# Smaller hot-table lookup plan (two hot fields in the two middle blocks, none in the last), with the pair schedule derived from each block's first pair

A Trainium2 kernel in raw Bass, reviewed for correctness before it was run.

## The reference

~~~python
import numpy as np
import jax
import jax.numpy as jnp
def _softmax(x, axis=-1):
    return jax.nn.softmax(x, axis=axis)
def _gelu(x):
    return jax.nn.gelu(x, approximate=True)
def _silu(x):
    return jax.nn.silu(x)
def _sigmoid(x):
    return jax.nn.sigmoid(x)
def _layernorm(x, axis=-1, eps=1e-05):
    m = jnp.mean(x, axis=axis, keepdims=True)
    v = jnp.var(x, axis=axis, keepdims=True)
    return (x - m) / jnp.sqrt(v + eps)
def _scatter_add(tgt, idx, src, axis=0):
    return tgt.at[idx].add(src)
def _segment_sum(src, seg, n):
    return jax.ops.segment_sum(src, seg, n)
kernel_name = 'mk_dlrm_tower_d1_rec_r8_2fca9b'
def setup_inputs(seed: int=0):
    np.random.seed(seed)
    _w = jnp.asarray
    def _rec_inputs():
        import jax
        import jax.numpy as jnp
        _tk = jax.random.key(seed)
        dense_ctx = jax.random.normal(jax.random.fold_in(_tk, 190), (512, 16), jnp.float32)
        ids = jnp.stack([jax.random.randint(jax.random.fold_in(_tk, 200 + f), (512,), 0, v, jnp.int32) for f, v in enumerate([12500, 1000, 1000, 1250, 12500, 12500, 12500, 1000, 12500, 1000, 1250, 1250, 1000, 1250, 1000, 1000, 12500, 1250, 12500, 1250, 12500, 1250, 1250, 1000, 1000, 1250, 1250, 1250, 1250, 1250, 1000, 1000])], axis=1)
        tbl_0 = 0.05 * jax.random.normal(jax.random.fold_in(_tk, 500 + 0), (12500, 256), jnp.float32)
        tbl_1 = 0.05 * jax.random.normal(jax.random.fold_in(_tk, 500 + 1), (1000, 256), jnp.float32)
        tbl_2 = 0.05 * jax.random.normal(jax.random.fold_in(_tk, 500 + 2), (1000, 256), jnp.float32)
        tbl_3 = 0.05 * jax.random.normal(jax.random.fold_in(_tk, 500 + 3), (1250, 256), jnp.float32)
        tbl_4 = 0.05 * jax.random.normal(jax.random.fold_in(_tk, 500 + 4), (12500, 256), jnp.float32)
        tbl_5 = 0.05 * jax.random.normal(jax.random.fold_in(_tk, 500 + 5), (12500, 256), jnp.float32)
        tbl_6 = 0.05 * jax.random.normal(jax.random.fold_in(_tk, 500 + 6), (12500, 256), jnp.float32)
        tbl_7 = 0.05 * jax.random.normal(jax.random.fold_in(_tk, 500 + 7), (1000, 256), jnp.float32)
        tbl_8 = 0.05 * jax.random.normal(jax.random.fold_in(_tk, 500 + 8), (12500, 256), jnp.float32)
        tbl_9 = 0.05 * jax.random.normal(jax.random.fold_in(_tk, 500 + 9), (1000, 256), jnp.float32)
        tbl_10 = 0.05 * jax.random.normal(jax.random.fold_in(_tk, 500 + 10), (1250, 256), jnp.float32)
        tbl_11 = 0.05 * jax.random.normal(jax.random.fold_in(_tk, 500 + 11), (1250, 256), jnp.float32)
        tbl_12 = 0.05 * jax.random.normal(jax.random.fold_in(_tk, 500 + 12), (1000, 256), jnp.float32)
        tbl_13 = 0.05 * jax.random.normal(jax.random.fold_in(_tk, 500 + 13), (1250, 256), jnp.float32)
        tbl_14 = 0.05 * jax.random.normal(jax.random.fold_in(_tk, 500 + 14), (1000, 256), jnp.float32)
        tbl_15 = 0.05 * jax.random.normal(jax.random.fold_in(_tk, 500 + 15), (1000, 256), jnp.float32)
        tbl_16 = 0.05 * jax.random.normal(jax.random.fold_in(_tk, 500 + 16), (12500, 256), jnp.float32)
        tbl_17 = 0.05 * jax.random.normal(jax.random.fold_in(_tk, 500 + 17), (1250, 256), jnp.float32)
        tbl_18 = 0.05 * jax.random.normal(jax.random.fold_in(_tk, 500 + 18), (12500, 256), jnp.float32)
        tbl_19 = 0.05 * jax.random.normal(jax.random.fold_in(_tk, 500 + 19), (1250, 256), jnp.float32)
        tbl_20 = 0.05 * jax.random.normal(jax.random.fold_in(_tk, 500 + 20), (12500, 256), jnp.float32)
        tbl_21 = 0.05 * jax.random.normal(jax.random.fold_in(_tk, 500 + 21), (1250, 256), jnp.float32)
        tbl_22 = 0.05 * jax.random.normal(jax.random.fold_in(_tk, 500 + 22), (1250, 256), jnp.float32)
        tbl_23 = 0.05 * jax.random.normal(jax.random.fold_in(_tk, 500 + 23), (1000, 256), jnp.float32)
        tbl_24 = 0.05 * jax.random.normal(jax.random.fold_in(_tk, 500 + 24), (1000, 256), jnp.float32)
        tbl_25 = 0.05 * jax.random.normal(jax.random.fold_in(_tk, 500 + 25), (1250, 256), jnp.float32)
        tbl_26 = 0.05 * jax.random.normal(jax.random.fold_in(_tk, 500 + 26), (1250, 256), jnp.float32)
        tbl_27 = 0.05 * jax.random.normal(jax.random.fold_in(_tk, 500 + 27), (1250, 256), jnp.float32)
        tbl_28 = 0.05 * jax.random.normal(jax.random.fold_in(_tk, 500 + 28), (1250, 256), jnp.float32)
        tbl_29 = 0.05 * jax.random.normal(jax.random.fold_in(_tk, 500 + 29), (1250, 256), jnp.float32)
        tbl_30 = 0.05 * jax.random.normal(jax.random.fold_in(_tk, 500 + 30), (1000, 256), jnp.float32)
        tbl_31 = 0.05 * jax.random.normal(jax.random.fold_in(_tk, 500 + 31), (1000, 256), jnp.float32)
        _rk = jax.random.fold_in(_tk, 7)
        W_top1 = 0.0441942 * jax.random.normal(jax.random.fold_in(_tk, 801), (512, 512), jnp.float32)
        W_top2 = 0.0441942 * jax.random.normal(jax.random.fold_in(_tk, 802), (512, 256), jnp.float32)
        W_top3 = 0.0625 * jax.random.normal(jax.random.fold_in(_tk, 803), (256, 1), jnp.float32)
        b_top1 = jnp.zeros((512,), jnp.float32)
        b_top2 = jnp.zeros((256,), jnp.float32)
        return (dense_ctx, ids, tbl_0, tbl_1, tbl_2, tbl_3, tbl_4, tbl_5, tbl_6, tbl_7, tbl_8, tbl_9, tbl_10, tbl_11, tbl_12, tbl_13, tbl_14, tbl_15, tbl_16, tbl_17, tbl_18, tbl_19, tbl_20, tbl_21, tbl_22, tbl_23, tbl_24, tbl_25, tbl_26, tbl_27, tbl_28, tbl_29, tbl_30, tbl_31, W_top1, b_top1, W_top2, b_top2, W_top3)
    dense_ctx, ids, tbl_0, tbl_1, tbl_2, tbl_3, tbl_4, tbl_5, tbl_6, tbl_7, tbl_8, tbl_9, tbl_10, tbl_11, tbl_12, tbl_13, tbl_14, tbl_15, tbl_16, tbl_17, tbl_18, tbl_19, tbl_20, tbl_21, tbl_22, tbl_23, tbl_24, tbl_25, tbl_26, tbl_27, tbl_28, tbl_29, tbl_30, tbl_31, W_top1, b_top1, W_top2, b_top2, W_top3 = _rec_inputs()
    def _L0_rec_setup():
        import jax, jax.numpy as jnp
        import numpy as np
        B, N, D = (1024, 32, 256)
        key = jax.random.key(seed)
        x = jax.random.normal(key, (B, N, D), dtype=jnp.float32)
        return {'x': x}
    _L0_rec_all = _L0_rec_setup()
    _L0_rec_in = {k: v for k, v in _L0_rec_all.items() if k in ()}
    del _L0_rec_all
    return {'dense_ctx': dense_ctx, 'ids': ids, 'tbl_0': tbl_0, 'tbl_1': tbl_1, 'tbl_2': tbl_2, 'tbl_3': tbl_3, 'tbl_4': tbl_4, 'tbl_5': tbl_5, 'tbl_6': tbl_6, 'tbl_7': tbl_7, 'tbl_8': tbl_8, 'tbl_9': tbl_9, 'tbl_10': tbl_10, 'tbl_11': tbl_11, 'tbl_12': tbl_12, 'tbl_13': tbl_13, 'tbl_14': tbl_14, 'tbl_15': tbl_15, 'tbl_16': tbl_16, 'tbl_17': tbl_17, 'tbl_18': tbl_18, 'tbl_19': tbl_19, 'tbl_20': tbl_20, 'tbl_21': tbl_21, 'tbl_22': tbl_22, 'tbl_23': tbl_23, 'tbl_24': tbl_24, 'tbl_25': tbl_25, 'tbl_26': tbl_26, 'tbl_27': tbl_27, 'tbl_28': tbl_28, 'tbl_29': tbl_29, 'tbl_30': tbl_30, 'tbl_31': tbl_31, 'W_top1': W_top1, 'b_top1': b_top1, 'W_top2': W_top2, 'b_top2': b_top2, 'W_top3': W_top3}
def reference(dense_ctx, ids, tbl_0, tbl_1, tbl_2, tbl_3, tbl_4, tbl_5, tbl_6, tbl_7, tbl_8, tbl_9, tbl_10, tbl_11, tbl_12, tbl_13, tbl_14, tbl_15, tbl_16, tbl_17, tbl_18, tbl_19, tbl_20, tbl_21, tbl_22, tbl_23, tbl_24, tbl_25, tbl_26, tbl_27, tbl_28, tbl_29, tbl_30, tbl_31, W_top1, b_top1, W_top2, b_top2, W_top3):
    import jax
    import jax.numpy as jnp
    def _L0_rec_ref(x):
        import jax, jax.numpy as jnp
        import numpy as np
        B, N, D = (1024, 32, 256)
        b, n, d = x.shape
        iu, ju = jnp.triu_indices(n, k=1)
        dots = jnp.einsum('bnd,bmd->bnm', x, x)
        return dots[:, iu, ju]
    e = jnp.stack([tbl_0[ids[:, 0]], tbl_1[ids[:, 1]], tbl_2[ids[:, 2]], tbl_3[ids[:, 3]], tbl_4[ids[:, 4]], tbl_5[ids[:, 5]], tbl_6[ids[:, 6]], tbl_7[ids[:, 7]], tbl_8[ids[:, 8]], tbl_9[ids[:, 9]], tbl_10[ids[:, 10]], tbl_11[ids[:, 11]], tbl_12[ids[:, 12]], tbl_13[ids[:, 13]], tbl_14[ids[:, 14]], tbl_15[ids[:, 15]], tbl_16[ids[:, 16]], tbl_17[ids[:, 17]], tbl_18[ids[:, 18]], tbl_19[ids[:, 19]], tbl_20[ids[:, 20]], tbl_21[ids[:, 21]], tbl_22[ids[:, 22]], tbl_23[ids[:, 23]], tbl_24[ids[:, 24]], tbl_25[ids[:, 25]], tbl_26[ids[:, 26]], tbl_27[ids[:, 27]], tbl_28[ids[:, 28]], tbl_29[ids[:, 29]], tbl_30[ids[:, 30]], tbl_31[ids[:, 31]]], axis=1)
    z = _L0_rec_ref(e)
    z = z.reshape(z.shape[0], -1)
    h = jnp.concatenate([z, dense_ctx], axis=1)
    h = jnp.maximum(h @ W_top1 + b_top1, 0.0)
    h = jnp.maximum(h @ W_top2 + b_top2, 0.0)
    y = h @ W_top3
    return y
_drawn_inputs = setup_inputs
def setup_inputs(seed=0):
    import zlib
    import numpy as np
    out = dict(_drawn_inputs(seed))
    spreads = {'b_top1': (0.0, 0.1), 'b_top2': (0.0, 0.1)}
    factors = {}
    for name, (base, spread) in spreads.items():
        noise = np.random.default_rng([zlib.crc32(name.encode()), seed]).standard_normal(out[name].shape)
        drawn = base * np.exp(spread * noise) if base else spread * noise
        out[name] = jnp.asarray(drawn.astype(out[name].dtype))
    for name, factor in factors.items():
        out[name] = (out[name] * factor).astype(out[name].dtype)
    return out
~~~

## The kernel before

This version passed the check below.

Parts that the change does not touch are left out, as marked.

~~~python
from contextlib import ExitStack
import concourse.bass as bass
from concourse import mybir
F32 = mybir.dt.float32
I32 = mybir.dt.int32
U8 = mybir.dt.uint8
ALU = mybir.AluOpType
ACT = mybir.ActivationFunctionType
P = 128
FIELDS = 32
QUADS = P // FIELDS
BATCH = 512
DIM = 256
CHUNKS = DIM // P
GROUPS = BATCH // QUADS
SLOTS = FIELDS // QUADS
H1 = 512
H2 = 256
N1 = H1 // P
N2 = H2 // P
DENSE = 16
ROW_BYTES = DIM * 4
BLOCK = 128
BLOCKS = BATCH // BLOCK
BLOCK_GROUPS = BLOCK // QUADS
HOTS = (0, 4, 4, 2)
HOT = max(HOTS)
HOT_CHUNKS = 8
HOT_BATCH = BATCH - BLOCK
UNIT = tuple((l, b) for b in range(BLOCKS - 1) for l in range(HOT - HOTS[b + 1], HOT))
UNITS = len(UNIT)
UNIT_STEPS = HOT_CHUNKS * CHUNKS
MASKS = 3
COLD = tuple(FIELDS - hot for hot in HOTS)
OWN = tuple(QUADS * cold for cold in COLD)
BLOCK_FETCHES = tuple(BLOCK_GROUPS - hot for hot in HOTS)
FIRST_FETCH = tuple(sum(BLOCK_FETCHES[:b]) for b in range(BLOCKS))
FETCHES = sum(BLOCK_FETCHES)
PAIRS = FETCHES // 2
RING = 10
PARTS = tuple((BLOCK_GROUPS * b + first, BLOCK_GROUPS * b + end) for b in range(BLOCKS)
              for first, end in (((0, 16), (16, 32)) if b < BLOCKS - 2 else
                                 ((0, 16), (16, 24), (24, 32)) if b < BLOCKS - 1 else
                                 ((0, 8), (8, 16), (16, 24), (24, 32))))
SET = 32
SETS = BLOCK // SET
FIRST_SET = len(PARTS) - SETS
HALF = FIELDS // 2
FOURS = HALF // QUADS
PACKED = FOURS + 1
ALONE = ((3, 15, 0), (2, 11, 60))
MOVED = ((1, 7, 20, 0), (0, 3, 24, 1))
DENSE_ALONE = 104
MOVES = len(ALONE) + len(MOVED)
SINGLE = (43, 83, 109)
SP_ROWS = 320
ACT_ROWS = P * len(SINGLE) - SP_ROWS
ACT_ROW_PAIRS = range(10, 42)
LOAD = 32
GATHERED = tuple(n for n in range(FETCHES) if n not in SINGLE)
FIRST_IDLE_PASSES = (26, 36)
WIDE = H2 // QUADS
TAIL = H2 + WIDE
SETS_AT = {52: ("h1", 0), 53: ("turn", 0), 54: ("h2", 0), 55: ("h1", 1), 56: ("turn", 1), 57: ("h2", 1)}
def block_of(fetch):
    return max(b for b in range(BLOCKS) if fetch >= FIRST_FETCH[b])
def group_of(fetch):
    b = block_of(fetch)
    return BLOCK_GROUPS * b + fetch - FIRST_FETCH[b]
def groups_by(pair):
    fetch = 2 * pair + 2
    return group_of(fetch) if fetch < FETCHES else GROUPS
def last_pair(b):
    return (FIRST_FETCH[b] + BLOCK_FETCHES[b]) // 2 - 1
def dots_by_pair():
    at = {}
    for part, (_, end) in enumerate(PARTS[:-1]):
        ready = next(pair for pair in range(PAIRS) if groups_by(pair) >= end)
        if part >= FIRST_SET:
            first, pieces = ready + 1, ((0, 4), (4, 8))
        elif end == BLOCK_GROUPS * (BLOCKS - 1):
            first, pieces = ready + 2, ((0, 8),)
        elif end == BLOCK_GROUPS * (BLOCKS - 1) - 8:
            first, pieces = ready + 2, ((0, 4), (4, 8))
        else:
            first, pieces = ready + 2, ((0, 2), (2, 4), (4, 6), (6, 8))
        for i, piece in enumerate(pieces):
            at.setdefault(first + i, []).append((part, piece))
    return at
DOTS_AT = dots_by_pair()
MOVE_AT = {**{20 + n: ((0, n),) for n in range(MOVES)}, **{34 + n: ((1, n),) for n in range(MOVES)},
           45: ((2, 0), (2, 1)), 46: ((2, 2), (2, 3))}
def mlp_stages():
    at = {}
    for n in range(2 * N1):
        at.setdefault(26 + n, []).append(("h1", 0, n // 2, n % 2, 2))
    for m in range(N2):
        at.setdefault(35 + m, []).append(("h2", 0, m))
    at.setdefault(38, []).append(("y", 0))
    for n in range(N1):
        at.setdefault(40 + n, []).append(("h1", 1, n // 2, n % 2, 2))
    for m in range(2, N1):
        at.setdefault(42 + m, []).append(("h1", 1, m, 0, 1))
    for m in range(N2):
        at.setdefault(47, []).append(("h2", 1, m))
    at.setdefault(48, []).append(("y", 1))
    for m in range(N1):
        at.setdefault(48 + m, []).append(("h1", 2, m, 0, 1))
    for m in range(N2):
        at.setdefault(53, []).append(("h2", 2, m))
    at.setdefault(54, []).append(("y", 2))
    return at
MLP_AT = mlp_stages()
def lookups_by_pair():
    at = {}
    pair = 1
    for unit in range(UNITS):
        first = 0
        for steps in (5, 5, 6) if unit in (0, 1, 2, 7) else (3, 3, 3, 3, 4) if unit > 7 else (4, 4, 4, 4):
            at[pair] = (unit, first, first + steps)
            first += steps
            pair += 1
    return at
LOOKUP_AT = lookups_by_pair()
UNIT_END = {unit: pair for pair, (unit, _, end) in LOOKUP_AT.items() if end == UNIT_STEPS}
FIRST_USE = {l: min(n for n, (table, _) in enumerate(UNIT) if table == l) for l, _ in UNIT}
UNIT_START = {unit: pair for pair, (unit, first, _) in LOOKUP_AT.items() if first == 0}
TAIL_AT = 17
LOAD_AT = {TAIL_AT: ("tail",), 1: ("table", 1, 0), 2: ("table", 1, 1), 4: ("table", 2, 0), 5: ("table", 2, 1), 6: ("ids", 1),
           7: ("table", 3, 0), 8: ("table", 3, 1), 9: ("ids", 2),
           **{10 + n: ("w1_packed", n) for n in range(PACKED)}, 16: ("w2",),
           **{24 + n: ("w1", n) for n in range(SLOTS)}}
def tower_kernel(nc, ids, single_ids, hot_ids, hot_tables, tables, dense, w1, w1_packed, w2, vectors, tail, y):
    with ExitStack() as ctx:
        def sb(name, shape, dt=F32):
            return ctx.enter_context(nc.sbuf_tensor(name, shape, dt))
        def psum(name, shape):
            return ctx.enter_context(nc.psum_tensor(name, shape, F32))
        def sem(name):
            return ctx.enter_context(nc.semaphore(name))
        ids_sb = sb("ids_sb", [P, 2, FETCHES], I32)
        idx = sb("idx", [P, FETCHES], I32)
        ident = sb("ident", [P, P])
        rows = sb("rows", [P, RING, DIM])
        single_sb = sb("single_sb", [1, 2, SP_ROWS + ACT_ROWS], I32)
        row_at = sb("row_at", [1, SP_ROWS + ACT_ROWS], I32)
        single_rows = sb("single_rows", [P, len(SINGLE), DIM])
        hot_ids_sb = sb("hot_ids_sb", [P, BLOCKS - 1, HOT, BLOCK], I32)
        hot_number_i = sb("hot_number_i", [P, HOT_CHUNKS], I32)
        hot_number = sb("hot_number", [P, HOT_CHUNKS])
        hot_sb = sb("hot_sb", [P, HOT, HOT_CHUNKS, DIM])
        mask = sb("mask", [P, MASKS, HOT_CHUNKS, BLOCK])
        hot_xt = sb("hot_xt", [P, CHUNKS, HOT_BATCH, HOT])
        xt = sb("xt", [P, 2, CHUNKS, 2, QUADS, FIELDS])
        last_xt = sb("last_xt", [P, BLOCKS - 1, CHUNKS, HOT, QUADS, FIELDS])
        z = sb("z", [P, SLOTS, BATCH])
        z_alone = sb("z_alone", [P, BATCH - BLOCK])
        w1_sb = sb("w1_sb", [P, SLOTS, H1])
        w1_packed_sb = sb("w1_packed_sb", [P, PACKED, H1])
        w2_sb = sb("w2_sb", [P, N1, H2])
        vec_sb = sb("vec_sb", [P, N1 + 2 * N2])
        h1 = sb("h1", [P, N1, BLOCK])
        tail_sb = sb("tail_sb", [P, TAIL])
        set_sums = sb("set_sums", [P, SETS, P])
# ... lines 165 to 168 left out
        adder = sb("adder", [P, SET])
        h2 = sb("h2", [P, N2, BLOCK])
        y_row = sb("y_row", [1, BATCH])
        single_u8 = single_rows[:].bitcast(U8)
        tables_u8 = tables.rearrange("r d -> (r d)").bitcast(U8)
        b1 = vec_sb[:, 0:N1]
        b2 = vec_sb[:, N1:N1 + N2]
        w3 = vec_sb[:, N1 + N2:N1 + 2 * N2]
        b2_row = tail_sb[:, 0:H2]
        w3_wide = tail_sb[:, H2:TAIL]
        xt_ps = psum("xt_ps", [P, 2, CHUNKS, 2, P])
        gram_ps = psum("gram_ps", [P, 3, 16, FIELDS])
        hot_ps = psum("hot_ps", [P, 4, BLOCK])
        act_ps = psum("act_ps", [P, 4, BLOCK])
        dve_ps = psum("dve_ps", [P, 4, BLOCK])
        h1_ps = [act_ps[:, 0, :], dve_ps[:, 0, :], act_ps[:, 1, :], dve_ps[:, 1, :]]
        h2_ps = [act_ps[:, 2, :], dve_ps[:, 2, :]]
        y_ps = dve_ps[0:1, 3, :]
        last_ps = [xt_ps[:, PAIRS % 2, 0, 0, :], hot_ps[:, 0, :]]
        last_shared_ps = [xt_ps[:, PAIRS % 2, 0:1, 0:1, OWN[-1]:P], hot_ps[:, 0:1, OWN[-1]:P].unsqueeze(1)]
        last_banks = [gram_ps[:, n].rearrange("p a b -> p (a b)")[:, 0:P]
                      for n in ((len(PARTS) - 2) % 3, (len(PARTS) - 3) % 3)]
        set_sum_ps = [hot_ps[:, 2, :]] * (SETS - 1) + [last_banks[0]]
        set_turned_ps = [hot_ps[:, 3, :]] * (SETS - 1) + [last_banks[1]]
        set_h2_ps = [act_ps[:, 3, 0:WIDE]] * (SETS - 1) + [dve_ps[:, 0, 0:WIDE]]
        set_y_ps = [xt_ps[0:1, n // (SETS - 1), 0, 0, SET * n:SET * (n + 1)] for n in range(SETS)]
        ids_loaded = sem("ids_loaded")
        single_loaded = sem("single_loaded")
        hot_ids_loaded = [sem(f"hot_ids_loaded_{n}") for n in range(BLOCKS - 1)]
        hot_loaded = [[sem(f"hot_loaded_{l}_{n}") for n in range(2)] for l in range(HOT)]
        dense_loaded = sem("dense_loaded")
        w1_loaded = sem("w1_loaded")
        w1_packed_loaded = sem("w1_packed_loaded")
        z_zeroed = sem("z_zeroed")
        dense_alone_loaded = sem("dense_alone_loaded")
        moved = [sem(f"moved_{b}") for b in range(BLOCKS - 1)]
        w2_loaded = sem("w2_loaded")
        vec_loaded = sem("vec_loaded")
# ... lines 207 to 247 left out
        z_by_quad = z[:].rearrange("p s (g q) -> p q g s", q=QUADS)
        def copy_dots(copy, quads, part, piece):
            first, end = PARTS[part]
            for q, jq in [(q, jq) for q in quads for jq in range(QUADS)][piece[0]:piece[1]]:
                if first < BLOCK_GROUPS * (BLOCKS - 1):
                    last = copy(
                        z_by_quad[FIELDS * jq:FIELDS * (jq + 1), q, first:end, :].rearrange(
                            "p g (h s) -> p g h s", s=FOURS),
                        gram_ps[FIELDS * q:FIELDS * (q + 1), part % 3, 0:end - first, :].rearrange(
                            "p g (h j s) -> p j g h s", j=QUADS, s=FOURS)[:, jq])
                    continue
                lo = 1 if jq == 0 else 0
                last = copy(
                    z_by_quad[FIELDS * jq:FIELDS * (jq + 1), q, first:end, lo:SLOTS],
                    gram_ps[FIELDS * q:FIELDS * (q + 1), part % 3, 0:end - first, SLOTS * jq + lo:SLOTS * (jq + 1)])
            return last
        def copy_own(copy, pair, places):
            bank = pair % 2
            if block_of(2 * pair) == 0:
                return copy(xt[:, bank, :, places].rearrange("p k l q f -> p (k l q f)"),
                            xt_ps[:, bank, :, places].rearrange("p k l r -> p (k l r)"))
            b = block_of(2 * pair)
            return copy(xt[:, bank, :, places].rearrange("p k l q f -> p (k l) q f")[:, :, :, 0:COLD[b]],
                        xt_ps[:, bank, :, places, 0:OWN[b]].rearrange("p k l (q f) -> p (k l) q f", q=QUADS))
        def copy_shared(copy, fetch, ps, chunks, count):
            b = block_of(fetch)
            field = fetch - FIRST_FETCH[b]
            to = last_xt[:, b - 1, chunks, 0:HOTS[b]].rearrange("p k g q f -> p k (g q) f")
            return copy(to[:, :, :, field:field + count].rearrange("p k s f -> p k f s"), ps)
        def place_hot(copy, pair):
            s = QUADS * group_of(2 * pair) - BLOCK
            b = block_of(2 * pair)
            return copy(xt[:, pair % 2].rearrange("p k l q f -> p k (l q) f")[:, :, :, COLD[b]:FIELDS],
                        hot_xt[:, :, s:s + 2 * QUADS, HOT - HOTS[b]:HOT])
        def place_hot_last(copy, b):
            s = BLOCK * b - QUADS * HOTS[b]
            return copy(last_xt[:, b - 1, :, 0:HOTS[b]].rearrange("p k g q f -> p k (g q) f")[:, :, :, COLD[b]:FIELDS],
                        hot_xt[:, :, s:s + QUADS * HOTS[b], HOT - HOTS[b]:HOT])
        def fetch_rows(engine, kind, lo, hi):
            _, starts = nc.values_load_multi_w_load_instructions(
                row_at[:, lo:hi], engines=[kind], min_val=0, max_val=(tables.shape[0] - 1) * ROW_BYTES,
                skip_runtime_bounds_check_because="each DMA checks its own address against the table's end")
            for n, start in enumerate(starts):
                at, p = divmod(lo + n, P)
                yield engine.dma_start(single_u8[p:p + 1, at, :], tables_u8[bass.ds(start, ROW_BYTES)]
                                       ).then_inc(single_landed[at], 16)
        block = ctx.enter_context(nc.Block())
        @block.sync
        def _(sp):
            sp.dma_start(ids_sb[:], ids).then_inc(ids_loaded, 16)
            sp.dma_start(single_sb[:], single_ids).then_inc(single_loaded, 16)
            sp.wait_ge(row_at_ready, 1)
            for lo in range(0, SP_ROWS, LOAD):
                for _ in fetch_rows(sp, mybir.EngineType.SP, lo, min(lo + LOAD, SP_ROWS)):
                    pass
            sp.wait_ge(y_copied, BLOCKS + 1)
            sp.dma_start(y.rearrange("b o -> o b"), y_row[:]).then_inc(y_stored, 16)
            sp.wait_ge(y_stored, 16)
# ... lines 306 to 323 left out
        def _(pe):
            def fetched(fetch):
                if fetch in SINGLE:
                    n = SINGLE.index(fetch)
                    pe.wait_ge(single_landed[n], 16 * P)
                    return single_rows[:, n, :]
                n = GATHERED.index(fetch)
                pe.wait_ge(rows_landed[n % RING], 16 * (n // RING + 1))
                return rows[:, n % RING, :]
            def transpose_fetch(fetch):
                x = fetched(fetch)
                for k in range(CHUNKS):
                    last = nc.tensor.transpose(xt_ps[:, fetch // 2 % 2, k, fetch % 2, :], x[:, P * k:P * (k + 1)],
                                               ident[:])
                last.then_inc(transposed, 1)
            def gram_group(g, group_xt):
                part = max(n for n in range(len(PARTS)) if g >= PARTS[n][0])
                at = g - PARTS[part][0]
                if at == 0 and part >= 3:
                    pe.wait_ge(z_dve, part - 2)
                    pe.wait_ge(z_act, part - 2)
                for k in range(CHUNKS):
                    for q in range(QUADS):
                        x = group_xt[:, k, q, :]
                        last = nc.tensor.matmul(gram_ps[FIELDS * q:FIELDS * (q + 1), part % 3, at, :],
                                                x, x, start=(k == 0), stop=(k == CHUNKS - 1))
                last.then_inc(gram_done, 1)
            def gram_fetch(fetch):
                gram_group(group_of(fetch), xt[:, fetch // 2 % 2, :, fetch % 2])
            def gram_last(b):
                pe.wait_ge(hot_placed_last, b)
                for n in range(HOTS[b]):
                    gram_group(BLOCK_GROUPS * (b + 1) - HOTS[b] + n, last_xt[:, b - 1, :, n])
            def wait_placed(pair):
                if block_of(2 * pair) > 0:
                    pe.wait_ge(hot_placed, pair - last_pair(0))
            def gram_pair(pair):
                pe.wait_ge(xt_ready, pair + 1)
                wait_placed(pair)
                for place in range(2):
                    gram_fetch(2 * pair + place)
                b = block_of(2 * pair)
                if b and pair == last_pair(b):
                    gram_last(b)
            def look_up(unit, first, end):
                l, b = UNIT[unit]
                for step in range(first, end):
                    k, c = divmod(step, HOT_CHUNKS)
                    if step == 0:
                        pe.wait_ge(mask_ready, unit + 1)
                        if unit:
                            pe.wait_ge(hot_copied, unit)
                    if unit == FIRST_USE[l] and k == 0 and c % (HOT_CHUNKS // 2) == 0:
                        pe.wait_ge(hot_loaded[l][2 * c // HOT_CHUNKS], 16)
                    last = nc.tensor.matmul(hot_ps[:, k, :], hot_sb[:, l, c, P * k:P * (k + 1)],
                                            mask[:, unit % MASKS, c, :],
                                            start=(c == 0), stop=(c == HOT_CHUNKS - 1))
                if end == UNIT_STEPS:
                    last.then_inc(looked_up, 1)
            def idle(passes):
                for _ in range(passes):
                    nc.tensor.transpose(hot_ps[:, 0, :], ident[:], ident[:])
            def h1_part(b, m, n, count):
                if n == 0:
                    if m == 0 and b:
                        pe.wait_ge(h2_act, b)
                    elif m == 1 and b:
                        pe.wait_ge(y_copied, b)
                    elif m >= 2:
                        pe.wait_ge(h1_dve if m % 2 else h1_act, 2 * b + 1)
                if n == 0 and m == 0:
                    parts = sum(end <= BLOCK_GROUPS * (b + 1) for _, end in PARTS)
                    pe.wait_ge(z_dve, parts)
                    pe.wait_ge(z_act, parts)
                    if b == 0:
                        pe.wait_ge(dense_alone_loaded, 16)
                        pe.wait_ge(w1_packed_loaded, 16 * PACKED)
                    pe.wait_ge(moved[b], 16 * MOVES)
                middle = PACKED - PACKED // count
                for s in range(middle * n, PACKED if n == count - 1 else middle):
# ... lines 404 to 431 left out
            def set_h2(n):
                if n == 0:
                    pe.wait_ge(tail_loaded, 16)
                    pe.wait_ge(adder_ready, 1)
                    pe.wait_ge(h2_act, BLOCKS - 1)
                elif n == SETS - 1:
                    pe.wait_ge(y_copied, BLOCKS - 1)
                else:
                    pe.wait_ge(set_parts_dve, n)
# ... lines 441 to 485 left out
            def mlp_at(pair):
                for kind, *what in MLP_AT.get(pair, ()):
# ... lines 488 to 491 left out
                    else:
                        y_all(*what)
            pe.wait_ge(ident_ready, 1)
            idle(FIRST_IDLE_PASSES[0])
            for place in range(2):
                transpose_fetch(place)
            idle(FIRST_IDLE_PASSES[1])
            for pair in range(1, PAIRS - 1):
                for place in range(2):
                    transpose_fetch(2 * pair + place)
# ... lines 502 to 505 left out
                set_at(pair)
            gram_pair(PAIRS - 2)
            transpose_fetch(FETCHES - 2)
            x = fetched(FETCHES - 1)
            pe.wait_ge(set_h1_act, 2)
            for k in range(CHUNKS):
                last = nc.tensor.transpose(last_ps[k], x[:, P * k:P * (k + 1)], ident[:])
            last.then_inc(transposed, 1)
            pe.wait_ge(xt_ready, PAIRS)
            wait_placed(PAIRS - 1)
            gram_fetch(FETCHES - 2)
            pe.wait_ge(xt_last_dve, 1)
            pe.wait_ge(xt_last_act, 1)
            gram_fetch(FETCHES - 1)
            gram_last(BLOCKS - 1)
            set_h1_sums(SETS - 2)
            set_h1_sums(SETS - 1)
            set_turn(SETS - 2)
            set_turn(SETS - 1)
            set_y(0)
            set_y(1)
            set_h2(SETS - 2)
            set_h2(SETS - 1)
            set_y(SETS - 2)
            set_y(SETS - 1)
        def last_own(copy, k):
            return copy(xt[:, (PAIRS - 1) % 2, k, 1, :, 0:COLD[-1]],
                        last_ps[k][:, 0:OWN[-1]].rearrange("p (q f) -> p q f", q=QUADS))
        def last_shared(copy, k):
            return copy_shared(copy, FETCHES - 1, last_shared_ps[k], slice(k, k + 1), 1)
        @block.vector
        def _(dve):
            dve.wait_ge(ids_loaded, 16)
            for lo, hi in ((0, RING + 1), (RING + 1, FETCHES)):
                nc.vector.tensor_tensor(idx[:, lo:hi], ids_sb[:, 0, lo:hi], ids_sb[:, 1, lo:hi],
                                        ALU.add).then_inc(idx_ready, 1)
            dve.wait_ge(single_loaded, 16)
            nc.vector.tensor_tensor(row_at[:], single_sb[:, 0, :], single_sb[:, 1, :],
                                    ALU.add).then_inc(row_summed, 1)
            dve.wait_ge(row_summed, 1)
            nc.vector.tensor_scalar(row_at[:], row_at[:], ROW_BYTES, None, ALU.mult).then_inc(row_at_ready, 1)
            nc.vector.memset(z_alone[:], 0.0).then_inc(z_zeroed, 1)
            nc.vector.memset(z[0:FIELDS, 0, BATCH - BLOCK:BATCH], 1.0).then_inc(z_zeroed, 1)
            dve.wait_ge(numbered, 1)
            nc.vector.tensor_copy(hot_number[:], hot_number_i[:]).then_inc(number_ready, 1)
            def make_mask(unit):
                l, b = UNIT[unit]
                if unit == 0:
                    dve.wait_ge(number_ready, 1)
                if unit == 0 or b != UNIT[unit - 1][1]:
                    dve.wait_ge(hot_ids_loaded[b], 16)
                if unit >= MASKS:
                    dve.wait_ge(looked_up, unit - MASKS + 1)
                for c in range(HOT_CHUNKS):
                    last = nc.vector.tensor_scalar(mask[:, unit % MASKS, c, :],
                                                   hot_ids_sb[:, b, l, :],
                                                   hot_number[:, c:c + 1], None, ALU.is_equal)
                last.then_inc(mask_ready, 1)
            def copy_pair(pair):
                dve.wait_ge(transposed, 2 * pair + 2)
                if block_of(2 * pair):
                    copy_shared(nc.vector.tensor_copy, 2 * pair, xt_ps[:, pair % 2, :, :, OWN[block_of(2 * pair)]:P],
                                slice(0, CHUNKS), 2)
                copy_own(nc.vector.tensor_copy, pair, slice(0, 2)).then_inc(xt_ready, 1)
            def dots(part, piece):
                dve.wait_ge(gram_done, PARTS[part][1])
                last = copy_dots(nc.vector.tensor_copy, (0, 1), part, piece)
                if piece[1] == 8:
                    last.then_inc(z_dve, 1)
            def h1_relu(b, m):
                dve.wait_ge(h1_done, N1 * b + m + 1)
                nc.vector.tensor_scalar(h1[:, m, :], h1_ps[m], b1[:, m:m + 1], 0.0,
                                        ALU.add, ALU.max).then_inc(h1_dve, 1)
            def h2_relu(b):
                dve.wait_ge(h2_done, N2 * b + 2)
                nc.vector.tensor_scalar(h2[:, 1, :], h2_ps[1], b2[:, 1:2], 0.0,
                                        ALU.add, ALU.max).then_inc(h2_dve, 1)
            def y_copy(b):
                dve.wait_ge(y_done, b + 1)
                nc.vector.tensor_copy(y_row[:, BLOCK * b:BLOCK * (b + 1)], y_ps).then_inc(y_copied, 1)
            def set_sum_terms(n):
                if n == 0:
                    dve.wait_ge(tail_loaded, 16)
                dve.wait_ge(set_h2_done, n + 1)
                nc.vector.scalar_tensor_tensor(set_terms[:, n, :], set_h2_ps[n], 0.0, w3_wide, ALU.max, ALU.mult,
                                               accum_out=set_parts[:, n:n + 1]).then_inc(set_parts_dve, 1)
            def mlp_behind(pair):
                if SETS_AT.get(pair - 1, ("", 0))[0] == "h2":
                    set_sum_terms(SETS_AT[pair - 1][1])
                for kind, b, *what in MLP_AT.get(pair - 1, ()):
                    if kind == "h1" and what[0] % 2 and what[1] == what[2] - 1:
                        h1_relu(b, what[0])
                    elif kind == "h2" and what[0] == 1:
                        h2_relu(b)
                    elif kind == "y":
                        y_copy(b)
            for pair in range(PAIRS - 1):
                if pair == 2:
                    dve.wait_ge(vec_loaded, 16)
                mlp_behind(pair)
                copy_pair(pair)
                if pair == 0:
                    make_mask(0)
                    make_mask(1)
                for unit in range(2, UNITS):
                    if pair == UNIT_START[unit] - 2:
                        make_mask(unit)
                for part, piece in DOTS_AT.get(pair, ()):
                    dots(part, piece)
                if pair == UNIT_END[UNITS - 1]:
                    dve.wait_ge(ident_ready, 1)
                    for q in range(QUADS):
                        here = slice(SET * q, SET * (q + 1))
                        nc.vector.tensor_copy(adder[here, :], ident[here, here])
                    nc.vector.tensor_copy(first_row[:], ident[:, 0:1].to_broadcast([P, SET])
                                          ).then_inc(adder_ready, 1)
            part = len(PARTS) - 1
            dve.wait_ge(transposed, FETCHES - 1)
            copy_shared(nc.vector.tensor_copy, FETCHES - 2, xt_ps[:, (PAIRS - 1) % 2, :, 0:1, OWN[-1]:P],
                        slice(0, CHUNKS), 1)
            copy_own(nc.vector.tensor_copy, PAIRS - 1, slice(0, 1)).then_inc(xt_ready, 1)
            dve.wait_ge(transposed, FETCHES)
            last_own(nc.vector.tensor_copy, 0)
            last_shared(nc.vector.tensor_copy, 0).then_inc(xt_last_dve, 1)
            dots(part, (0, 8))
            set_sum_terms(1)
            n = SETS - 1
            dve.wait_ge(set_summed, SETS)
            nc.vector.tensor_copy(set_sums[:, n, :], set_sum_ps[n]).then_inc(last_copied_dve, 1)
            dve.wait_ge(set_turned, SETS)
            nc.vector.tensor_scalar(set_h1[:, n].rearrange("p m s -> p (m s)"), set_turned_ps[n], 0.0, None,
                                    ALU.max).then_inc(last_h1_dve, 1)
            set_sum_terms(SETS - 2)
            set_sum_terms(SETS - 1)
            first = BLOCK * (BLOCKS - 1)
            for half, (lo, hi) in enumerate(((0, SETS - 1), (SETS - 1, SETS))):
                dve.wait_ge(set_y_done, hi)
                nc.vector.tensor_copy(y_row[:, first + SET * lo:first + SET * hi],
                                      xt_ps[0:1, half, 0, 0, SET * lo:SET * hi]).then_inc(y_copied, 1)
        @block.scalar
        def _(act):
            hot_by_row = hot_tables.rearrange("l (p c) d -> l p c d", c=HOT_CHUNKS)
            def load_table(l, n):
                half = slice(n * HOT_CHUNKS // 2, (n + 1) * HOT_CHUNKS // 2)
                act.dma_start(hot_sb[:, l, half, :], hot_by_row[l, :, half, :]).then_inc(hot_loaded[l][n], 16)
            def load_ids(b):
# ... lines 652 to 679 left out
            def load_at(pair):
                if pair in LOAD_AT:
# ... lines 682 to 690 left out
                    elif kind == "w1":
                        act.dma_start(w1_sb[:, what[0], :], w1[:, what[0], :]).then_inc(w1_loaded, 16)
                    elif kind == "tail":
                        act.dma_start(tail_sb[:], tail).then_inc(tail_loaded, 16)
                    else:
                        act.dma_start(w2_sb[:], w2.rearrange("(k p) n -> p k n", p=P)).then_inc(w2_loaded, 16)
            def all_rows():
# ... lines 698 to 701 left out
            def some_rows(pair):
                if pair in ACT_ROW_PAIRS:
                    if pair == ACT_ROW_PAIRS[0]:
                        act.wait_ge(row_at_ready, 1)
                    for _ in range(ACT_ROWS // len(ACT_ROW_PAIRS)):
                        next(rows_left)
            def copy_looked_up(unit):
                l, b = UNIT[unit]
                act.wait_ge(looked_up, unit + 1)
                nc.scalar.copy(hot_xt[:, :, BLOCK * b:BLOCK * (b + 1), l], hot_ps[:, 0:CHUNKS, :]
                               ).then_inc(hot_copied, 1)
            def copy_set(n):
                act.wait_ge(set_summed, n + 1)
                nc.scalar.copy(set_sums[:, n, :], set_sum_ps[n]).then_inc(set_copied, 1)
            def set_relu(n):
                act.wait_ge(set_turned, n + 1)
                nc.scalar.activation(set_h1[:, n].rearrange("p m s -> p (m s)"), set_turned_ps[n],
                                     ACT.Relu).then_inc(set_h1_act, 1)
            def place(pair):
                if block_of(2 * pair):
                    act.wait_ge(hot_copied, sum(HOTS[:block_of(2 * pair) + 1]))
                    act.wait_ge(gram_done, groups_by(pair - 2))
                    place_hot(nc.scalar.copy, pair).then_inc(hot_placed, 1)
                    b = block_of(2 * pair)
                    if 2 * pair == FIRST_FETCH[b]:
                        place_hot_last(nc.scalar.copy, b).then_inc(hot_placed_last, 1)
            def dots(part, piece):
                act.wait_ge(gram_done, PARTS[part][1])
                last = copy_dots(nc.scalar.copy, (2, 3), part, piece)
                if piece[1] == 8:
                    last.then_inc(z_act, 1)
            def h1_relu(b, m, wait=True):
                if wait:
                    act.wait_ge(h1_done, N1 * b + m + 1)
                nc.scalar.activation(h1[:, m, :], h1_ps[m], ACT.Relu, bias=b1[:, m:m + 1]).then_inc(h1_act, 1)
            def h2_relu(b):
                act.wait_ge(h2_done, N2 * b + 1)
                nc.scalar.activation(h2[:, 0, :], h2_ps[0], ACT.Relu, bias=b2[:, 0:1]).then_inc(h2_act, 1)
            def mlp_behind(pair):
                for kind, b, *what in MLP_AT.get(pair - 1, ()):
                    if kind == "h1" and what[0] % 2 == 0 and what[1] == what[2] - 1:
                        h1_relu(b, what[0])
                    elif kind == "h2" and what[0] == 0:
                        h2_relu(b)
                if pair - 1 in SETS_AT:
                    kind, n = SETS_AT[pair - 1]
                    if kind == "h1":
                        copy_set(n)
                    elif kind == "turn":
                        set_relu(n)
            for pair in range(PAIRS - 1):
                mlp_behind(pair)
                for unit in range(UNITS):
                    if UNIT_END[unit] == pair - 1:
                        copy_looked_up(unit)
                place(pair + 1)
                if pair == 2:
                    act.wait_ge(vec_loaded, 16)
                for part, piece in DOTS_AT.get(pair, ()):
                    dots(part, piece)
                for b, n in MOVE_AT.get(pair, ()):
                    move_dots(b, n)
                load_at(pair)
                some_rows(pair)
            part = len(PARTS) - 1
            act.wait_ge(transposed, FETCHES)
            last_own(nc.scalar.copy, 1)
            last_shared(nc.scalar.copy, 1).then_inc(xt_last_act, 1)
            dots(part, (0, 8))
            copy_set(SETS - 2)
            set_relu(SETS - 2)
def interaction_weights(w_top1, b_top1, order):
    import numpy as np
    out = np.zeros((QUADS, FIELDS, SLOTS, w_top1.shape[1]), w_top1.dtype)
    number = np.zeros((FIELDS, FIELDS), np.int64)
    i, j = np.triu_indices(FIELDS, k=1)
    number[i, j] = number[j, i] = np.arange(len(i))
    out[j // SLOTS, i, j % SLOTS] = w_top1[number[order[i], order[j]]]
    out[0, :DENSE, 0] = w_top1[len(i):]
    out[0, DENSE, 0] = b_top1
    return out.reshape(P, SLOTS, -1)
def packed_weights(w_top1, order):
    import numpy as np
# ... lines 785 to 787 left out
    number[i, j] = number[j, i] = np.arange(len(i))
    alone = {quad: first for quad, _, first in ALONE}
    free = {quad: FIELDS * to + first for quad, _, first, to in MOVED}
    for a, b in zip(i, j):
        h, quad, s = b // HALF, b % HALF // FOURS, b % FOURS
        if h:
            at = (FIELDS * quad + a, s)
        elif quad in free:
            at = (free[quad] + a, s)
# ... lines 797 to 801 left out
def kernel(**inputs):
# ... lines 803 to 842 left out
    args = [nc.dram_tensor(name, x.shape, mybir.dt.from_np(x.dtype), kind="ExternalInput").ap()
            for name, x in arrays.items()]
    y = nc.dram_tensor("y", (BATCH, 1), F32, kind="ExternalOutput").ap()
# ... lines 846 to 849 left out
~~~

## The change

The change shrinks the on-chip one-hot lookups from ten units over four tables to four units over two, and leaves the last block to plain gathers. Fetches grow from 118 to 124, but the shared rows and hot placement disappear from the kernel's latency-critical tail. The moves, MLP stages and set stages are re-timed relative to `FIRST_PAIR`. The hot-block tests become tests on `HOTS[b]`, so that any block may have no hot fields.

~~~diff
--- before.py
+++ after.py
@@ -22,9 +22,9 @@
 ROW_BYTES = DIM * 4
 BLOCK = 128
 BLOCKS = BATCH // BLOCK
 BLOCK_GROUPS = BLOCK // QUADS
-HOTS = (0, 4, 4, 2)
+HOTS = (0, 2, 2, 0)
 HOT = max(HOTS)
 HOT_CHUNKS = 8
 HOT_BATCH = BATCH - BLOCK
 UNIT = tuple((l, b) for b in range(BLOCKS - 1) for l in range(HOT - HOTS[b + 1], HOT))
@@ -51,18 +51,20 @@
 ALONE = ((3, 15, 0), (2, 11, 60))
 MOVED = ((1, 7, 20, 0), (0, 3, 24, 1))
 DENSE_ALONE = 104
 MOVES = len(ALONE) + len(MOVED)
-SINGLE = (43, 83, 109)
+SINGLE = (43, 83, 111)
 SP_ROWS = 320
 ACT_ROWS = P * len(SINGLE) - SP_ROWS
 ACT_ROW_PAIRS = range(10, 42)
 LOAD = 32
 GATHERED = tuple(n for n in range(FETCHES) if n not in SINGLE)
 FIRST_IDLE_PASSES = (26, 36)
 WIDE = H2 // QUADS
 TAIL = H2 + WIDE
-SETS_AT = {52: ("h1", 0), 53: ("turn", 0), 54: ("h2", 0), 55: ("h1", 1), 56: ("turn", 1), 57: ("h2", 1)}
+FIRST_PAIR = tuple(first // 2 for first in FIRST_FETCH)
+SETS_AT = {FIRST_PAIR[-1] + n: what for n, what in ((8, ("h1", 0)), (9, ("turn", 0)), (10, ("h2", 0)),
+                                                    (11, ("h1", 1)), (12, ("turn", 1)), (13, ("h2", 1)))}
 def block_of(fetch):
     return max(b for b in range(BLOCKS) if fetch >= FIRST_FETCH[b])
 def group_of(fetch):
     b = block_of(fetch)
@@ -71,8 +73,10 @@
     fetch = 2 * pair + 2
     return group_of(fetch) if fetch < FETCHES else GROUPS
 def last_pair(b):
     return (FIRST_FETCH[b] + BLOCK_FETCHES[b]) // 2 - 1
+def placed_by(pair):
+    return sum(HOTS[block_of(2 * n)] > 0 for n in range(pair + 1))
 def dots_by_pair():
     at = {}
     for part, (_, end) in enumerate(PARTS[:-1]):
         ready = next(pair for pair in range(PAIRS) if groups_by(pair) >= end)
@@ -87,37 +91,36 @@
         for i, piece in enumerate(pieces):
             at.setdefault(first + i, []).append((part, piece))
     return at
 DOTS_AT = dots_by_pair()
-MOVE_AT = {**{20 + n: ((0, n),) for n in range(MOVES)}, **{34 + n: ((1, n),) for n in range(MOVES)},
-           45: ((2, 0), (2, 1)), 46: ((2, 2), (2, 3))}
+MOVE_AT = {**{FIRST_PAIR[1] + 4 + n: ((0, n),) for n in range(MOVES)},
+           **{FIRST_PAIR[2] + 4 + n: ((1, n),) for n in range(MOVES)},
+           FIRST_PAIR[3] + 1: ((2, 0), (2, 1)), FIRST_PAIR[3] + 2: ((2, 2), (2, 3))}
 def mlp_stages():
     at = {}
     for n in range(2 * N1):
         at.setdefault(26 + n, []).append(("h1", 0, n // 2, n % 2, 2))
     for m in range(N2):
         at.setdefault(35 + m, []).append(("h2", 0, m))
     at.setdefault(38, []).append(("y", 0))
-    for n in range(N1):
-        at.setdefault(40 + n, []).append(("h1", 1, n // 2, n % 2, 2))
-    for m in range(2, N1):
-        at.setdefault(42 + m, []).append(("h1", 1, m, 0, 1))
+    for m in range(N1):
+        at.setdefault(FIRST_PAIR[2] + 9 + m, []).append(("h1", 1, m, 0, 1))
     for m in range(N2):
-        at.setdefault(47, []).append(("h2", 1, m))
-    at.setdefault(48, []).append(("y", 1))
+        at.setdefault(FIRST_PAIR[2] + 14, []).append(("h2", 1, m))
+    at.setdefault(FIRST_PAIR[2] + 15, []).append(("y", 1))
     for m in range(N1):
-        at.setdefault(48 + m, []).append(("h1", 2, m, 0, 1))
+        at.setdefault(FIRST_PAIR[3] + 4 + m, []).append(("h1", 2, m, 0, 1))
     for m in range(N2):
-        at.setdefault(53, []).append(("h2", 2, m))
-    at.setdefault(54, []).append(("y", 2))
+        at.setdefault(FIRST_PAIR[3] + 9, []).append(("h2", 2, m))
+    at.setdefault(FIRST_PAIR[3] + 10, []).append(("y", 2))
     return at
 MLP_AT = mlp_stages()
 def lookups_by_pair():
     at = {}
-    pair = 1
+    pair = 3
     for unit in range(UNITS):
         first = 0
-        for steps in (5, 5, 6) if unit in (0, 1, 2, 7) else (3, 3, 3, 3, 4) if unit > 7 else (4, 4, 4, 4):
+        for steps in (3, 3, 3, 3, 4):
             at[pair] = (unit, first, first + steps)
             first += steps
             pair += 1
     return at
@@ -125,10 +128,9 @@
 UNIT_END = {unit: pair for pair, (unit, _, end) in LOOKUP_AT.items() if end == UNIT_STEPS}
 FIRST_USE = {l: min(n for n, (table, _) in enumerate(UNIT) if table == l) for l, _ in UNIT}
 UNIT_START = {unit: pair for pair, (unit, first, _) in LOOKUP_AT.items() if first == 0}
 TAIL_AT = 17
-LOAD_AT = {TAIL_AT: ("tail",), 1: ("table", 1, 0), 2: ("table", 1, 1), 4: ("table", 2, 0), 5: ("table", 2, 1), 6: ("ids", 1),
-           7: ("table", 3, 0), 8: ("table", 3, 1), 9: ("ids", 2),
+LOAD_AT = {TAIL_AT: ("tail",), 2: ("table", 1, 0), 3: ("table", 1, 1), 5: ("ids", 1),
            **{10 + n: ("w1_packed", n) for n in range(PACKED)}, 16: ("w2",),
            **{24 + n: ("w1", n) for n in range(SLOTS)}}
 def tower_kernel(nc, ids, single_ids, hot_ids, hot_tables, tables, dense, w1, w1_packed, w2, vectors, tail, y):
     with ExitStack() as ctx:
@@ -184,9 +186,8 @@
         h1_ps = [act_ps[:, 0, :], dve_ps[:, 0, :], act_ps[:, 1, :], dve_ps[:, 1, :]]
         h2_ps = [act_ps[:, 2, :], dve_ps[:, 2, :]]
         y_ps = dve_ps[0:1, 3, :]
         last_ps = [xt_ps[:, PAIRS % 2, 0, 0, :], hot_ps[:, 0, :]]
-        last_shared_ps = [xt_ps[:, PAIRS % 2, 0:1, 0:1, OWN[-1]:P], hot_ps[:, 0:1, OWN[-1]:P].unsqueeze(1)]
         last_banks = [gram_ps[:, n].rearrange("p a b -> p (a b)")[:, 0:P]
                       for n in ((len(PARTS) - 2) % 3, (len(PARTS) - 3) % 3)]
         set_sum_ps = [hot_ps[:, 2, :]] * (SETS - 1) + [last_banks[0]]
         set_turned_ps = [hot_ps[:, 3, :]] * (SETS - 1) + [last_banks[1]]
@@ -262,11 +263,11 @@
                     gram_ps[FIELDS * q:FIELDS * (q + 1), part % 3, 0:end - first, SLOTS * jq + lo:SLOTS * (jq + 1)])
             return last
         def copy_own(copy, pair, places):
             bank = pair % 2
-            if block_of(2 * pair) == 0:
-                return copy(xt[:, bank, :, places].rearrange("p k l q f -> p (k l q f)"),
-                            xt_ps[:, bank, :, places].rearrange("p k l r -> p (k l r)"))
+            if not HOTS[block_of(2 * pair)]:
+                return copy(xt[:, bank, :, places].rearrange("p k l q f -> p k (l q f)"),
+                            xt_ps[:, bank, :, places].rearrange("p k l r -> p k (l r)"))
             b = block_of(2 * pair)
             return copy(xt[:, bank, :, places].rearrange("p k l q f -> p (k l) q f")[:, :, :, 0:COLD[b]],
                         xt_ps[:, bank, :, places, 0:OWN[b]].rearrange("p k l (q f) -> p (k l) q f", q=QUADS))
         def copy_shared(copy, fetch, ps, chunks, count):
@@ -350,21 +351,21 @@
                 last.then_inc(gram_done, 1)
             def gram_fetch(fetch):
                 gram_group(group_of(fetch), xt[:, fetch // 2 % 2, :, fetch % 2])
             def gram_last(b):
-                pe.wait_ge(hot_placed_last, b)
+                pe.wait_ge(hot_placed_last, sum(hot > 0 for hot in HOTS[:b + 1]))
                 for n in range(HOTS[b]):
                     gram_group(BLOCK_GROUPS * (b + 1) - HOTS[b] + n, last_xt[:, b - 1, :, n])
             def wait_placed(pair):
-                if block_of(2 * pair) > 0:
-                    pe.wait_ge(hot_placed, pair - last_pair(0))
+                if HOTS[block_of(2 * pair)]:
+                    pe.wait_ge(hot_placed, placed_by(pair))
             def gram_pair(pair):
                 pe.wait_ge(xt_ready, pair + 1)
                 wait_placed(pair)
                 for place in range(2):
                     gram_fetch(2 * pair + place)
                 b = block_of(2 * pair)
-                if b and pair == last_pair(b):
+                if HOTS[b] and pair == last_pair(b):
                     gram_last(b)
             def look_up(unit, first, end):
                 l, b = UNIT[unit]
                 for step in range(first, end):
@@ -516,9 +517,8 @@
             gram_fetch(FETCHES - 2)
             pe.wait_ge(xt_last_dve, 1)
             pe.wait_ge(xt_last_act, 1)
             gram_fetch(FETCHES - 1)
-            gram_last(BLOCKS - 1)
             set_h1_sums(SETS - 2)
             set_h1_sums(SETS - 1)
             set_turn(SETS - 2)
             set_turn(SETS - 1)
@@ -530,10 +530,8 @@
             set_y(SETS - 1)
         def last_own(copy, k):
             return copy(xt[:, (PAIRS - 1) % 2, k, 1, :, 0:COLD[-1]],
                         last_ps[k][:, 0:OWN[-1]].rearrange("p (q f) -> p q f", q=QUADS))
-        def last_shared(copy, k):
-            return copy_shared(copy, FETCHES - 1, last_shared_ps[k], slice(k, k + 1), 1)
         @block.vector
         def _(dve):
             dve.wait_ge(ids_loaded, 16)
             for lo, hi in ((0, RING + 1), (RING + 1, FETCHES)):
@@ -562,9 +560,9 @@
                                                    hot_number[:, c:c + 1], None, ALU.is_equal)
                 last.then_inc(mask_ready, 1)
             def copy_pair(pair):
                 dve.wait_ge(transposed, 2 * pair + 2)
-                if block_of(2 * pair):
+                if HOTS[block_of(2 * pair)]:
                     copy_shared(nc.vector.tensor_copy, 2 * pair, xt_ps[:, pair % 2, :, :, OWN[block_of(2 * pair)]:P],
                                 slice(0, CHUNKS), 2)
                 copy_own(nc.vector.tensor_copy, pair, slice(0, 2)).then_inc(xt_ready, 1)
             def dots(part, piece):
@@ -620,14 +618,11 @@
                     nc.vector.tensor_copy(first_row[:], ident[:, 0:1].to_broadcast([P, SET])
                                           ).then_inc(adder_ready, 1)
             part = len(PARTS) - 1
             dve.wait_ge(transposed, FETCHES - 1)
-            copy_shared(nc.vector.tensor_copy, FETCHES - 2, xt_ps[:, (PAIRS - 1) % 2, :, 0:1, OWN[-1]:P],
-                        slice(0, CHUNKS), 1)
             copy_own(nc.vector.tensor_copy, PAIRS - 1, slice(0, 1)).then_inc(xt_ready, 1)
             dve.wait_ge(transposed, FETCHES)
-            last_own(nc.vector.tensor_copy, 0)
-            last_shared(nc.vector.tensor_copy, 0).then_inc(xt_last_dve, 1)
+            last_own(nc.vector.tensor_copy, 0).then_inc(xt_last_dve, 1)
             dots(part, (0, 8))
             set_sum_terms(1)
             n = SETS - 1
             dve.wait_ge(set_summed, SETS)
@@ -717,9 +712,9 @@
                 act.wait_ge(set_turned, n + 1)
                 nc.scalar.activation(set_h1[:, n].rearrange("p m s -> p (m s)"), set_turned_ps[n],
                                      ACT.Relu).then_inc(set_h1_act, 1)
             def place(pair):
-                if block_of(2 * pair):
+                if HOTS[block_of(2 * pair)]:
                     act.wait_ge(hot_copied, sum(HOTS[:block_of(2 * pair) + 1]))
                     act.wait_ge(gram_done, groups_by(pair - 2))
                     place_hot(nc.scalar.copy, pair).then_inc(hot_placed, 1)
                     b = block_of(2 * pair)
@@ -764,10 +759,9 @@
                 load_at(pair)
                 some_rows(pair)
             part = len(PARTS) - 1
             act.wait_ge(transposed, FETCHES)
-            last_own(nc.scalar.copy, 1)
-            last_shared(nc.scalar.copy, 1).then_inc(xt_last_act, 1)
+            last_own(nc.scalar.copy, 1).then_inc(xt_last_act, 1)
             dots(part, (0, 8))
             copy_set(SETS - 2)
             set_relu(SETS - 2)
 def interaction_weights(w_top1, b_top1, order):
~~~

## The check

The check is the build for the chip, then a run in the instruction-level simulator with its race detector on. The run must end, and the outputs must be finite and agree with the reference within bounds. The ways it can end:

A. it passes
B. a data race: two accesses to the same memory (SBUF, PSUM or DRAM) that nothing orders, a PSUM bank conflict among them
C. a semaphore race: a wait that different increments can meet, or an increment or clear that is not ordered with a wait and can change what the wait sees
D. deadlock or hang: instructions wait on each other for ever, whether the build finds the cycle, the simulator stops, or the run times out
E. NaN or inf turns up in an output or on the way
F. wrong values: finite, but they differ from the reference by more than the check allows
G. a read of memory that was never written or still holds another tile's data, or an access out of bounds
H. the build refuses the kernel: no space, an operand or instruction that the hardware rules do not allow, or a check of the builder such as low-precision accumulation
I. the chip stops the program with an error

## The review, before the run

New constants:
- `BLOCK_FETCHES` = (32, 30, 30, 32) and `FIRST_FETCH` = (0, 32, 62, 92).
- `FETCHES` = 124, `PAIRS` = 62 and `FIRST_PAIR` = (0, 16, 31, 46).
- `UNIT` = ((0,0), (1,0), (0,1), (1,1)).

**Lookups.** Units run at pairs 3–7, 8–12, 13–17 and 18–22, and ACT copies them at pairs 8, 13, 18 and 23. `place(16)` runs in ACT pair 15 and needs `hot_copied` 2. `place(31)` runs in pair 30 and needs 4. Both counts are reached earlier in ACT's own stream. Mask slot 0 is reused by unit 3 behind `looked_up >= 1`. Safe.

**Hot placement.** Pairs 16–45 each increment `hot_placed` once, and `placed_by` gives 1..30. `hot_placed_last` reaches 1 and then 2, as `gram_last` asks. Safe.

**`xt` reuse entering block 3.** DVE now overwrites columns 30:32 that ACT wrote for pair 45. The PE waits for that placement before the gram, and DVE waits for a later transpose. Ordered.

**Shapes.** `copy_own` with `slice(0, 1)` gives [P, 2, 128] on both sides. `copy_shared` gives [P, 2, 2, 8] on both sides. Safe.

**Last fetch.** `last_ps[0]` moves to `xt_ps` bank 0, which is free once `xt_ready >= 61`. `last_ps[1]` in `hot_ps` sits behind `set_h1_act >= 2`. Safe.

**Dots, moves and MLP.** Block 1 dots end at pair 35 and its moves start there. Block 2 dots end at pair 47, with moves at 47 and 48. h1 runs at 40–43 and 50–53, and h2/y at 45/46 and 55/56. The `h1_act`, `h1_dve`, `h2_act` and `y_copied` waits still keep the PE out of a bank being read. Safe.

**Set stages, the least trustworthy place.** `SETS_AT` now has ("h2", 1) at 46 + 13 = 59. DVE runs `for pair in range(PAIRS - 1)`, so pairs 0..60. `mlp_behind(60)` therefore looks up `SETS_AT.get(59)` and calls `set_sum_terms(1)`.

The tail still has its own explicit `set_sum_terms(1)` after `dots(part, (0, 8))`. Before the change the entry was at 57 and the loop ended at pair 57. `mlp_behind(58)` never ran, so the tail call was the only one. The last block gained one pair and the schedule did not absorb it. Set 1 is now summed twice.

The second call rewrites the same value. Its read of `act_ps[:, 3]` should precede `set_h2(2)`, through the DVE copy of set 3 that `set_turn(SETS - 1)` must await. The harm is its extra `.then_inc(set_parts_dve, 1)`:

| DVE call | `set_parts_dve` after |
|---|---|
| set 0 | 1 |
| set 1 (loop) | 2 |
| set 1 (tail) | 3 |
| set 2 | 4 |
| set 3 | 5 |

`set_y` is not shown, but it consumes `set_parts[:, n]`, and `set_parts_dve` is the only semaphore on that write. Its wait must be n + 1.

`set_y(2)` waits for 3, which the duplicate call already supplies. Nothing orders its read of `set_parts[:, 2:3]` with DVE's write. `set_y(3)` waits for 4, which set 2 supplies.

The PE reaches `set_y(3)` right after `set_h2(3)` and `set_y(2)`. DVE's set 3 call only starts at `set_h2_done >= 4`, so the PE probably reads column 3 before it is written. The earlier waits in the PE tail (`y_copied`, and whatever guards set 3's h1) are met by DVE work ahead of sets 2 and 3, so they do not help.

This is an unordered SBUF write and read between DVE and PE. If the detector missed it, the PE could read a `set_parts` column that was never written. Extra increments cannot block a `wait_ge`, so there is no hang. All increments come from DVE in program order, so a semaphore race is unlikely.

The host packing code is not shown. Block 0 already exercises a block with no hot fields.

A 0.04, B 0.68, C 0.03, D 0.03, E 0.11, F 0.04, G 0.05, H 0.02, I 0.00

Forecast: B

## The result

The version failed with a data race.

~~~text
RaceCondition: Single-core race (core 0)
READ(set_parts) without proper synchronization with prior op WRITE(set_parts) which is DVE instruction #243, but this READ is only synchronized with DVE instructions through #242.
Prior Instruction I-3906 : DVE TensorScalarPtr wait:S[set_h2_done]>=3 out=[dt.float32@set_terms_set+128:[[256, 128], [1, 64]], dt.float32@set_parts_set+2:[[4, 128], [1, 1]]] in=[dt.float32@act_ps_set+384:[[512, 128], [1, 64]], 0, dt.float32@tail_sb_set+256:[[320, 128], [1, 64]]] op0=AluOpType.max reverse0=False op1=AluOpType.mult reverse1=False apply_transpose=False is_tensor_scalar_addr=False is_scalar_tensor_tensor=True is_tensor_tensor_scan=False negate_second_output=False  update:S[set_parts_dve]++1
Current Instruction I-3537 :  PE Matmult wait:S[set_parts_dve]>=3 out=[dt.float32@xt_ps_set+64:[[1024, 1], [1, 32]]] in=[dt.float32@adder_set:[[32, 128], [1, 32]], dt.float32@set_parts_set+2:[[4, 128], [1, 1]]] start_tensor_calc=True stop_tensor_calc=True tile_size=(128, 32) tile_position=(0, 0)  update:S[set_y_done]++1
~~~

## The repair

A later version passed the same check. Against the failing version:

~~~diff
--- before.py
+++ after.py
@@ -56,20 +56,20 @@
 SP_ROWS = 320
 ACT_ROWS = P * len(SINGLE) - SP_ROWS
 ACT_ROW_PAIRS = range(10, 42)
 LOAD = 32
 GATHERED = tuple(n for n in range(FETCHES) if n not in SINGLE)
 FIRST_IDLE_PASSES = (26, 36)
 WIDE = H2 // QUADS
 TAIL = H2 + WIDE
 FIRST_PAIR = tuple(first // 2 for first in FIRST_FETCH)
-SETS_AT = {FIRST_PAIR[-1] + n: what for n, what in ((8, ("h1", 0)), (9, ("turn", 0)), (10, ("h2", 0)),
-                                                    (11, ("h1", 1)), (12, ("turn", 1)), (13, ("h2", 1)))}
+SETS_AT = {PAIRS - n: what for n, what in ((7, ("h1", 0)), (6, ("turn", 0)), (5, ("h2", 0)),
+                                           (4, ("h1", 1)), (3, ("turn", 1)), (2, ("h2", 1)))}
 def block_of(fetch):
     return max(b for b in range(BLOCKS) if fetch >= FIRST_FETCH[b])
 def group_of(fetch):
     b = block_of(fetch)
     return BLOCK_GROUPS * b + fetch - FIRST_FETCH[b]
 def groups_by(pair):
     fetch = 2 * pair + 2
     return group_of(fetch) if fetch < FETCHES else GROUPS
 def last_pair(b):
~~~

## Why

**The schedule entry.** The failing version anchors the set stages to the start of the last block: `SETS_AT = {FIRST_PAIR[-1] + n: what ...}`, with `("h2", 1)` at offset 13. The offsets 8 to 13 reproduce the old table, because the last block used to start at pair 44 and 44 + 8..13 is 52..57.

The end of that block moved relative to its start. Changing the last hot count from 2 to 0 raises `BLOCK_FETCHES[3]` from 30 to 32, so the block has 16 pairs instead of 15. `PAIRS` goes from 59 to 62.

| | before | failing | repaired |
|---|---|---|---|
| `PAIRS` | 59 | 62 | 62 |
| pair of `("h2", 1)` | 57 | 59 | 60 |
| last DVE loop pair | 57 | 60 | 60 |

**Two callers for set 1.** DVE runs the sum one pair late: `if SETS_AT.get(pair - 1, ("", 0))[0] == "h2":` inside `mlp_behind`, for `pair in range(PAIRS - 1)`. With the entry at 57 and the loop ending at 57, `mlp_behind` never saw it. The explicit `set_sum_terms(1)` after `dots(part, (0, 8))` was then the only call.

With the entry at 59, `mlp_behind(60)` finds it and calls `set_sum_terms(1)`, and the tail calls it again.

**The count.** Each call ends in `.then_inc(set_parts_dve, 1)`. The calls are now set 0, set 1, set 1 again, set 2 and set 3, so the value 3 is reached by the repeat of set 1. Set 2's own increment is the fourth.

The reported matmul waits for `S[set_parts_dve]>=3`, reads `set_parts_set+2` and writes `xt_ps_set+64`. Since `set_y_ps[n]` for n below 3 starts at `SET * n` in the first half of `xt_ps`, and 64 = 32 · 2, this is `set_y(2)`. The unordered write waits for `S[set_h2_done]>=3` and writes `set_parts_set+2`, so it is `set_sum_terms(2)`.

The tool says that the read is ordered only through DVE #242, and the write is #243. In the DVE code, the instruction before `set_sum_terms(SETS - 2)` is the ReLU that increments `last_h1_dve`. The PE has therefore seen DVE's progress up to that point and no further, and the early third increment adds nothing.

**The repair.** Only the `SETS_AT` lines change. They now count back from `PAIRS`, at 55 to 60, which is the same distance from the end as in the passing version (59 − 7 = 52, 59 − 2 = 57).

The entry that matters is `(2, ("h2", 1))`. At pair 60 the PE still runs it, because its loop covers `range(1, PAIRS - 1)`. No DVE trip sees it, since `mlp_behind(60)` looks at 59, which is now `("turn", 1)`. The tail call is again the only one, the increments run 1, 2, 3, 4, and the wait for 3 means that set 2 has been summed.

This restores the ordering and does not merely quiet the detector. The other five entries shift by one pair with it and keep the spacing; the extra increment does not depend on them. Moving only the last entry to 60, or deleting the tail's `set_sum_terms(1)` while it stays at 59, should also restore the count (neither run).

**Not settled.** The message covers set 2. By the same count, `set_y(3)`, if it waits for 4, would be released by set 2; no message shows that. The lines inside `set_y` are left out, and only the wait for 3 is confirmed.

## On a chip

The fault would probably do harm on a chip: the PE could multiply a `set_parts` column that DVE has not yet written and put wrong values into the last block's outputs. This rests on the code's wait counts and on the Trainium skill's page "Trainium Architecture — The Big Picture", which says that engines run in parallel and that unsynchronised access to shared memory is a real hazard; no chip run is shown.

## The review in hindsight

The review was right in both cause and letter. The deciding step was to compare the new entry with the loop's end: "The last block gained one pair and the schedule did not absorb it. Set 1 is now summed twice." It then tabulated `set_parts_dve` call by call and found that the repeat supplies the value for which `set_y(2)` waits.

The body of `set_y` is left out, and the review inferred "Its wait must be n + 1" from `set_parts_dve` being the only semaphore on that write. The message confirms this for n = 2. It also argued, with some of those waits left out of the print, that the PE's earlier waits are met by DVE work ahead of sets 2 and 3, which matches "through #242".

Its expectation that column 3 would be read too early follows from the same count, but the tool reported column 2, so that part stays unshown.

## What to carry to other kernels

When a table drives a loop and a hand-written tail finishes the remaining stages, check where each entry falls against the loop's last trip after any change of the trip count. An entry anchored to the start of a block drifts from the tail when the block grows, so consider anchoring to the end what the tail completes, and check that its inputs are still produced before its new place. Then recount every increment of the semaphore: a repeated stage may rewrite the same values and still release a later waiter one step early.
